# Expert stage start-up: slot rows regrouped into uneven packs, their loads split between the sync and gpsimd queues, normalisation interleaved with residuals, and TensorE kept busy during the scatter

A Trainium2 kernel in raw Bass, reviewed for correctness before it was run.

## The reference

~~~python
import numpy as np
import jax
import jax.numpy as jnp
def _softmax(x, axis=-1):
    return jax.nn.softmax(x, axis=axis)
def _gelu(x):
    return jax.nn.gelu(x, approximate=True)
def _silu(x):
    return jax.nn.silu(x)
def _sigmoid(x):
    return jax.nn.sigmoid(x)
def _layernorm(x, axis=-1, eps=1e-05):
    m = jnp.mean(x, axis=axis, keepdims=True)
    v = jnp.var(x, axis=axis, keepdims=True)
    return (x - m) / jnp.sqrt(v + eps)
def _scatter_add(tgt, idx, src, axis=0):
    return tgt.at[idx].add(src)
def _segment_sum(src, seg, n):
    return jax.ops.segment_sum(src, seg, n)
kernel_name = 'mk_flamingo_gated_d1_seqx_r8_bcef39'
def setup_inputs(seed: int=0):
    np.random.seed(seed)
    _w = jnp.asarray
    def _rec_inputs():
        import jax
        import jax.numpy as jnp
        _rk = jax.random.key(seed)
        x = 0.0001212 + 1 * jax.random.normal(jax.random.fold_in(_rk, 1), (8, 128, 128), jnp.float32)
        _lenS = 128 - jax.random.randint(jax.random.fold_in(_rk, 7), (8,), 0, max(1, 128 // 4) + 1, jnp.int32)
        _lenS2 = 128 - jax.random.randint(jax.random.fold_in(_rk, 8), (8,), 0, max(1, 128 // 4) + 1, jnp.int32)
        _ctx_1024P = jax.random.normal(jax.random.fold_in(_rk, 11), (8, 16, 128), jnp.float32)
        _ctx_1024c = jax.random.dirichlet(jax.random.fold_in(_rk, 511), 0.3 * jnp.ones((16,), jnp.float32), (8, 128))
        _ctx_1024t = jnp.einsum('bsk,bkd->bsd', _ctx_1024c, _ctx_1024P)
        _ctx_1024t = _ctx_1024t * jax.lax.rsqrt(jnp.mean(jnp.square(_ctx_1024t)) + 1e-12) * 0.953939
        ctx_1024 = -0.000125008 + 0.999885 * (_ctx_1024t + 0.3 * jax.random.normal(jax.random.fold_in(_rk, 611), (8, 128, 128), jnp.float32))
        _g = jax.random.normal(jax.random.fold_in(_rk, 9001), (2, 1), jnp.float32)
        _g = jnp.sign(_g) * jnp.maximum(jnp.abs(_g), 1.0) + (_g == 0) * 1.0
        g_xattn = _g[0]
        g_ffn = _g[1]
        return (x, ctx_1024, g_xattn, g_ffn)
    x, ctx_1024, g_xattn, g_ffn = _rec_inputs()
    def _L0_xattn_setup():
        import jax, jax.numpy as jnp
        import numpy as np
        B, L, D_MODEL, N_HEADS = (4, 1024, 128, 16)
        D_DEPTH = D_MODEL // N_HEADS
        def _split_heads(x):
            b, l, _ = x.shape
            return x.reshape(b, l, N_HEADS, D_DEPTH).transpose(0, 2, 1, 3)
        def _combine_heads(x):
            b, _, l, _ = x.shape
            return x.transpose(0, 2, 1, 3).reshape(b, l, D_MODEL)
        key = jax.random.key(seed)
        ks = jax.random.split(key, 8)
        s = 1.0 / np.sqrt(D_MODEL)
        return {'v': jax.random.normal(ks[0], (B, L, D_MODEL), dtype=jnp.float32), 'k': jax.random.normal(ks[1], (B, L, D_MODEL), dtype=jnp.float32), 'q': jax.random.normal(ks[2], (B, L, D_MODEL), dtype=jnp.float32), 'wq_w': jax.random.normal(ks[3], (D_MODEL, D_MODEL), dtype=jnp.float32) * s, 'wq_b': jnp.zeros((D_MODEL,), jnp.float32), 'wk_w': jax.random.normal(ks[4], (D_MODEL, D_MODEL), dtype=jnp.float32) * s, 'wk_b': jnp.zeros((D_MODEL,), jnp.float32), 'wv_w': jax.random.normal(ks[5], (D_MODEL, D_MODEL), dtype=jnp.float32) * s, 'wv_b': jnp.zeros((D_MODEL,), jnp.float32), 'wc_w': jax.random.normal(ks[6], (D_MODEL, D_MODEL), dtype=jnp.float32) * s, 'wc_b': jnp.zeros((D_MODEL,), jnp.float32)}
    _L0_xattn_all = _L0_xattn_setup()
    _L0_xattn_in = {k: v for k, v in _L0_xattn_all.items() if k in ('wq_w', 'wq_b', 'wk_w', 'wk_b', 'wv_w', 'wv_b', 'wc_w', 'wc_b')}
    del _L0_xattn_all
    def _L0_ffn_setup():
        import jax, jax.numpy as jnp
        import numpy as np
        B, S, D, E, F = (2, 256, 128, 8, 512)
        key = jax.random.key(seed)
        ks = jax.random.split(key, 4)
        return {'hidden_states': jax.random.normal(ks[0], (B, S, D), dtype=jnp.float32), 'Wr': jax.random.normal(ks[1], (D, E), dtype=jnp.float32) * (1.0 / np.sqrt(D)), 'W1': jax.random.normal(ks[2], (E, D, F), dtype=jnp.float32) * (1.0 / np.sqrt(D)), 'b1': jnp.zeros((E, F), dtype=jnp.float32), 'W2': jax.random.normal(ks[3], (E, F, D), dtype=jnp.float32) * (1.0 / np.sqrt(F)), 'b2': jnp.zeros((E, D), dtype=jnp.float32)}
    _L0_ffn_all = _L0_ffn_setup()
    _L0_ffn_in = {k: v for k, v in _L0_ffn_all.items() if k in ('Wr', 'W1', 'b1', 'W2', 'b2')}
    del _L0_ffn_all
    return {'x': x, 'ctx_1024': ctx_1024, 'g_xattn': g_xattn, 'g_ffn': g_ffn, 'L0_xattn_wq_w': _L0_xattn_in['wq_w'], 'L0_xattn_wq_b': _L0_xattn_in['wq_b'], 'L0_xattn_wk_w': _L0_xattn_in['wk_w'], 'L0_xattn_wk_b': _L0_xattn_in['wk_b'], 'L0_xattn_wv_w': _L0_xattn_in['wv_w'], 'L0_xattn_wv_b': _L0_xattn_in['wv_b'], 'L0_xattn_wc_w': _L0_xattn_in['wc_w'], 'L0_xattn_wc_b': _L0_xattn_in['wc_b'], 'L0_ffn_Wr': _L0_ffn_in['Wr'], 'L0_ffn_W1': _L0_ffn_in['W1'], 'L0_ffn_b1': _L0_ffn_in['b1'], 'L0_ffn_W2': _L0_ffn_in['W2'], 'L0_ffn_b2': _L0_ffn_in['b2']}
def reference(x, ctx_1024, g_xattn, g_ffn, L0_xattn_wq_w, L0_xattn_wq_b, L0_xattn_wk_w, L0_xattn_wk_b, L0_xattn_wv_w, L0_xattn_wv_b, L0_xattn_wc_w, L0_xattn_wc_b, L0_ffn_Wr, L0_ffn_W1, L0_ffn_b1, L0_ffn_W2, L0_ffn_b2):
    import jax
    import jax.numpy as jnp
    def _L0_xattn_ref(v, k, q, wq_w, wq_b, wk_w, wk_b, wv_w, wv_b, wc_w, wc_b):
        import jax, jax.numpy as jnp
        import numpy as np
        B, L, D_MODEL, N_HEADS = (4, 1024, 128, 16)
        D_DEPTH = D_MODEL // N_HEADS
        def _split_heads(x):
            b, l, _ = x.shape
            return x.reshape(b, l, N_HEADS, D_DEPTH).transpose(0, 2, 1, 3)
        def _combine_heads(x):
            b, _, l, _ = x.shape
            return x.transpose(0, 2, 1, 3).reshape(b, l, D_MODEL)
        q_heads = jax.nn.elu(_split_heads(q @ wq_w + wq_b)) + 1.0
        k_heads = jax.nn.elu(_split_heads(k @ wk_w + wk_b)) + 1.0
        v_heads = _split_heads(v @ wv_w + wv_b)
        k_cumsum = jnp.cumsum(k_heads, axis=1)
        attn_free = q_heads * (k_heads / k_cumsum) * v_heads
        return _combine_heads(attn_free) @ wc_w + wc_b
    def _L0_ffn_ref(hidden_states, Wr, W1, b1, W2, b2):
        import jax, jax.numpy as jnp
        import numpy as np
        B, S, D, E, F = (2, 256, 128, 8, 512)
        b, s, d = hidden_states.shape
        e = Wr.shape[1]
        x = hidden_states.reshape(b * s, d)
        router_logits = x @ Wr
        router_probs = jax.nn.softmax(router_logits, axis=-1)
        expert_idx = jnp.argmax(router_probs, axis=-1)
        p_max = jnp.max(router_probs, axis=-1, keepdims=True)
        def expert_mlp(w1, bb1, w2, bb2):
            h = jax.nn.gelu(x @ w1 + bb1, approximate=False)
            return h @ w2 + bb2
        outs = jax.vmap(expert_mlp)(W1, b1, W2, b2)
        onehot = jax.nn.one_hot(expert_idx, e, dtype=x.dtype)
        next_states = jnp.einsum('te,etd->td', onehot, outs)
        out = p_max * next_states
        return out.reshape(b, s, d)
    x = x + jnp.tanh(g_xattn[0]) * _L0_xattn_ref(ctx_1024, ctx_1024, _layernorm(x, axis=-1), L0_xattn_wq_w, L0_xattn_wq_b, L0_xattn_wk_w, L0_xattn_wk_b, L0_xattn_wv_w, L0_xattn_wv_b, L0_xattn_wc_w, L0_xattn_wc_b)
    x = x + jnp.tanh(g_ffn[0]) * _L0_ffn_ref(_layernorm(x, axis=-1), L0_ffn_Wr, L0_ffn_W1, L0_ffn_b1, L0_ffn_W2, L0_ffn_b2)
    return x
_drawn_inputs = setup_inputs
def setup_inputs(seed=0):
    import zlib
    import numpy as np
    out = dict(_drawn_inputs(seed))
    spreads = {'L0_xattn_wq_b': (0.0, 0.27),
     'L0_xattn_wk_b': (0.0, 0.34),
     'L0_xattn_wv_b': (0.0, 0.1),
     'L0_xattn_wc_b': (0.0, 0.1),
     'L0_ffn_b1': (0.0, 0.345),
     'L0_ffn_b2': (0.0, 0.1)}
    factors = {}
    for name, (base, spread) in spreads.items():
        noise = np.random.default_rng([zlib.crc32(name.encode()), seed]).standard_normal(out[name].shape)
        drawn = base * np.exp(spread * noise) if base else spread * noise
        out[name] = jnp.asarray(drawn.astype(out[name].dtype))
    for name, factor in factors.items():
        out[name] = (out[name] * factor).astype(out[name].dtype)
    return out
~~~

## The kernel before

This version passed the check below.

~~~python
from contextlib import ExitStack
import concourse.bass as bass
from concourse import mybir
ALU = mybir.AluOpType
ACT = mybir.ActivationFunctionType
F32 = mybir.dt.float32
BF16 = mybir.dt.bfloat16
I32 = mybir.dt.int32
U32 = mybir.dt.uint32
AX_X = mybir.AxisListType.X
P = 128
HEADS = 16
EPS = 1e-5
NO_TOKEN = 65535
def gated_block_kernel(nc, x, ctx, kq_params, vcr_params, expert_biases, w1, w2, out):
    B, S, D = x.shape
    E, _, F = w1.shape
    T = B * S
    NT = T // P
    NH = 2
    TH = NT // NH
    W = TH * P
    FC = F // P
    BLOCKS = (T + E * (P - 1)) // P
    RING = 3
    G = BLOCKS // RING
    MU, RS, GATE, ID, ROW = D, D + 1, D + 2, D + 3, D + 4
    NB = F + D
    BP, BROWS = 32, 72
    assert S == P and D == P and W == 512 and F == 512 and BLOCKS == G * RING and E == 8
    x_rows = x.rearrange("b p d -> p b d")
    ctx_rows = ctx.rearrange("b p d -> p b d")
    out_rows = out.rearrange("b p d -> (b p) d")
    NONE = E * T
    SLOTS = NONE + P
    COPIES = 5
    assert SLOTS % (P * COPIES) == 0
    slots = nc.dram_tensor("slots", (SLOTS, ROW), F32).ap()
    with ExitStack() as stack:
        def sb(name, shape, dt=F32):
            return stack.enter_context(nc.sbuf_tensor(name, shape, dt))
        def sem(name):
            return stack.enter_context(nc.semaphore(name))
        x_sb = sb("x_sb", [P, NT, D])
        c_sb = sb("c_sb", [P, NT, D])
        kq_sb = sb("kq_sb", [P, 2 * D + 4])
        wk_sb, wq_sb = kq_sb[:, 0:D], kq_sb[:, D:2 * D]
        bk_sb, bq_sb, g_sb = kq_sb[:, 2 * D:2 * D + 1], kq_sb[:, 2 * D + 1:2 * D + 2], kq_sb[:, 2 * D + 2:2 * D + 4]
        vcr_sb = sb("vcr_sb", [P, 3 * D + E + 1])
        wv_sb, wc_sb, wr_sb = vcr_sb[:, 0:D], vcr_sb[:, D:2 * D], vcr_sb[:, 2 * D:2 * D + E]
        bv_sb, bc_sb = vcr_sb[:, 2 * D + E:2 * D + E + 1], vcr_sb[:, 2 * D + E + 1:3 * D + E + 1]
        be_sb = sb("be_sb", [BROWS, NB])
        w2_sb = sb("w2_sb", [P, E, FC, D])
        diff = sb("diff", [P, P])
        ident = sb("ident", [P, P])
        diff_i = sb("diff_i", [P, P], I32)
        depth_diff = sb("depth_diff", [P, P], I32)
        same_depth = sb("same_depth", [P, P])
        minus_half = sb("minus_half", [P, TH])
        head_sum = sb("head_sum", [P, P])
        before = sb("before", [P, P], BF16)
        ones = sb("ones", [P, P], BF16)
        rev = sb("rev", [P, E])
        ediff = sb("ediff", [P, E, E])
        not_later = sb("not_later", [P, E, E])
        first_slot = sb("first_slot", [P, BLOCKS])
        row_no = sb("row_no", [BROWS, 1], I32)
        row_low = sb("row_low", [BROWS, 1], I32)
        row_e = sb("row_e", [BROWS, 1])
        expert_slot = sb("expert_slot", [1, TH, E], BF16)
        no_rows = sb("no_rows", [P, SLOTS // P // COPIES * ROW], U32)
        stats = sb("stats", [P, NT, 6])
        mv = sb("mv", [P, NT, 2])
        xn = sb("xn", [P, NT, D])
        tg = sb("tg", [P, 2])
        xb = sb("xb", [P, NT, D])
        cT, xnT, kexp, krelu, qexp, qrelu, kf, qf, inv, share, qk, attn = (
            sb(n, [P, T]) for n in ("cT", "xnT", "kexp", "krelu", "qexp", "qrelu", "kf", "qf", "inv", "share", "qk", "attn"))
        gated_bc = sb("gated_bc", [P, D])
        rows = sb("rows", [P, NT, ROW])
        stats2 = sb("stats2", [P, NT, 6])
        xn2 = sb("xn2", [P, NT, D])
        xn2T = sb("xn2T", [P, T])
        top = sb("top", [P, NT])
        below = sb("below", [P, NT, E])
        expo = sb("expo", [P, NT, E])
        total = sb("total", [P, NT])
        pmax = sb("pmax", [P, NT])
        hit = sb("hit", [P, NT, E])
        score = sb("score", [P, NT, E])
        best = sb("best", [P, NT])
        onehot = sb("onehot", [P, NT, E], BF16)
        padded = sb("padded", [P, E], I32)
        room = sb("room", [P, E], I32)
        eprod = sb("eprod", [P, E, E])
        stop_of = sb("stop_of", [P, E])
        passed = sb("passed", [P, BLOCKS, E])
        eb_f = sb("eb_f", [P, BLOCKS])
        b_select = sb("b_select", [BROWS, BLOCKS], BF16)
        eb = sb("eb", [1, BLOCKS], I32)
        placed = sb("placed", [P, NT, E])
        pos_f = sb("pos_f", [P, NT])
        room_before = sb("room_before", [1, BLOCKS, E])
        used_before = sb("used_before", [1, BLOCKS])
        slot_sum = sb("slot_sum", [1, BLOCKS])
        start_f = sb("start_f", [1, BLOCKS])
        start = sb("start", [1, BLOCKS], I32)
        pos = sb("pos", [P, NT], I32)
        b_parts = sb("b_parts", [BROWS, NB], BF16)
        b_mid = sb("b_mid", [BROWS, NB], BF16)
        b_rest = sb("b_rest", [BROWS, NB])
        slot_rows = sb("slot_rows", [P, BLOCKS, ROW])
        sx = sb("sx", [P, BLOCKS, D])
        sxT = sb("sxT", [P, BLOCKS, P])
        w1_sb = sb("w1_sb", [P, RING, F])
        hid = sb("hid", [P, RING, FC, P])
        gelu_warm = sb("gelu_warm", [P, 1])
        res = sb("res", [P, BLOCKS, D])
        ps = [stack.enter_context(nc.psum_tensor(f"ps{i}", [P, 512], F32)) for i in range(8)]
        x_in = [sem(f"x_in{h}") for h in range(NH)]
        c_in = [sem(f"c_in{h}") for h in range(NH)]
        kq_in, vcr_in, be_in, w2_in = sem("kq_in"), sem("vcr_in"), sem("be_in"), sem("w2_in")
        slots_cleared, slots_written = sem("slots_cleared"), sem("slots_written")
        rows_in = [sem(f"rows_in{g}") for g in range(G)]
        w1_in = [sem(f"w1_in{u}") for u in range(RING)]
        stored = sem("stored")
        diff_made, ident_made, masks_made, ones_made, norow_made, ids_made, iotas_made = (
            sem(n) for n in ("diff_made", "ident_made", "masks_made", "ones_made", "norow_made", "ids_made", "iotas_made"))
        half_made, eps_done, eps2_done = sem("half_made"), sem("eps_done"), sem("eps2_done")
        inv_done, row_made, bsel_done, gbc_done = sem("inv_done"), sem("row_made"), sem("bsel_done"), sem("gbc_done")
        share1_done, qk1_done = sem("share1_done"), sem("qk1_done")
        depth_made, earlier_made = sem("depth_made"), sem("earlier_made")
        (st_done, mv_done, rstd_done, xn_done, cT_ps, cT_done, xnT_ps, xnT_done, k_ps, q_ps, v_ps, sum_ps,
         k_act, q_act, kf_done, qf_done, share_done, qk_done, attn_done, tg_done, xb_done, y_ps, x1_done) = (
            sem(n) for n in ("st_done", "mv_done", "rstd_done", "xn_done", "cT_ps", "cT_done", "xnT_ps", "xnT_done",
                             "k_ps", "q_ps", "v_ps", "sum_ps", "k_act", "q_act", "kf_done", "qf_done",
                             "share_done", "qk_done", "attn_done", "tg_done", "xb_done", "y_ps", "x1_done"))
        (st2_done, mv2_done, rstd2_done, xn2_done, xn2T_ps, xn2T_done, logit_ps, logit_done, top_done, below_done,
         expo_done, total_done, pmax_done, gate_done, hit_done, score_done, best_done, onehot_done, count_ps,
         route_step, eb_done, place_done, pos_done) = (
            sem(n) for n in ("st2_done", "mv2_done", "rstd2_done", "xn2_done", "xn2T_ps", "xn2T_done", "logit_ps",
                             "logit_done", "top_done", "below_done", "expo_done", "total_done", "pmax_done",
                             "gate_done", "hit_done", "score_done", "best_done", "onehot_done", "count_ps",
                             "route_step", "eb_done", "place_done", "pos_done"))
        bpart_done, brest_done, rank_ps, start_done, eslot_made, sx_done, sxT_ps, sxT_done, h_ps, hid_done, e_ps, res_done = (
            sem(n) for n in ("bpart_done", "brest_done", "rank_ps", "start_done", "eslot_made", "sx_done", "sxT_ps", "sxT_done", "h_ps", "hid_done", "e_ps", "res_done"))
        block = stack.enter_context(nc.Block())
        @block.sync
        def _(sp):
            for h in range(NH):
                t = slice(h * TH, (h + 1) * TH)
                sp.dma_start(c_sb[:, t, :], ctx_rows[:, t, :]).then_inc(c_in[h], 16)
                sp.dma_start(x_sb[:, t, :], x_rows[:, t, :]).then_inc(x_in[h], 16)
            sp.dma_start(be_sb[:], expert_biases).then_inc(be_in, 16)
            sp.wait_ge(norow_made, 1)
            sp.dma_start(slots.rearrange("(p c b) r -> p c (b r)", p=P, c=COPIES),
                         no_rows[:].bitcast(F32).unsqueeze(1).broadcast_to([P, COPIES, SLOTS // P // COPIES * ROW]))\
              .then_inc(slots_cleared, 16)
            sp.dma_start(w2_sb[:], w2.rearrange("e (c p) d -> p e c d", p=P)).then_inc(w2_in, 16)
            def load_w1(b, u, used):
                e = sp.value_load(eb[0:1, bass.ds(b, 1)], min_val=0, max_val=E - 1)
                if used is not None:
                    sp.wait_ge(h_ps, used)
                sp.dma_start(w1_sb[:, u, :], w1[bass.ds(e, 1), :, :].rearrange("o d f -> d (o f)")).then_inc(w1_in[u], 16)
            sp.wait_ge(eb_done, 1)
            for u in range(RING):
                load_w1(u, u, None)
            sp.wait_ge(start_done, 1)
            sp.wait_ge(slots_written, 16 * NT)
            for b in range(BLOCKS):
                first = sp.value_load(start[0:1, b:b + 1], min_val=0, max_val=NONE)
                sp.dma_start(slot_rows[:, b, :], slots[bass.ds(first, P), :]).then_inc(rows_in[b // RING], 16)
            with sp.Fori(1, G) as i:
                for u in range(RING):
                    load_w1(RING * i + u, u, RING * i + u - (RING - 1))
        @block.gpsimd
        def _(pool):
            pool.iota(diff[:], [[1, P]], base=P, channel_multiplier=-1,
                      allow_small_or_imprecise_dtypes=True).then_inc(diff_made, 1)
            pool.memset(minus_half[:], -0.5).then_inc(half_made, 1)
            pool.memset(no_rows[:], NO_TOKEN).then_inc(norow_made, 1)
            pool.memset(ones[:], 1.0).then_inc(ones_made, 1)
            pool.iota(rows[:, :, ID].bitcast(I32), [[P, NT]], base=0, channel_multiplier=1).then_inc(ids_made, 1)
            def rstd(h, var, var_done, eps_done, done):
                pool.wait_ge(var_done, (h + 1) * TH)
                pool.tensor_scalar(var, var, EPS, None, ALU.add).then_inc(eps_done, 1)
                pool.wait_ge(eps_done, h + 1)
                pool.tensor_tensor(var, var, minus_half[:], ALU.pow).then_inc(done, 1)
            pool.wait_ge(half_made, 1)
            for h in range(NH):
                rstd(h, mv[:, h * TH:(h + 1) * TH, 1], mv_done, eps_done, rstd_done)
            pool.iota(rev[:], [[-1, E]], base=E, channel_multiplier=0,
                      allow_small_or_imprecise_dtypes=True).then_inc(iotas_made, 1)
            pool.iota(ediff[:], [[1, E], [-1, E]], base=0, channel_multiplier=0,
                      allow_small_or_imprecise_dtypes=True).then_inc(iotas_made, 1)
            pool.iota(first_slot[:], [[P, BLOCKS]], base=0, channel_multiplier=0,
                      allow_small_or_imprecise_dtypes=True).then_inc(iotas_made, 1)
            pool.iota(expert_slot[:], [[0, TH], [T, E]], base=0, channel_multiplier=0,
                      allow_small_or_imprecise_dtypes=True).then_inc(eslot_made, 1)
            pool.iota(row_no[:], [[0, 1]], base=0, channel_multiplier=1).then_inc(iotas_made, 1)
            pool.wait_ge(vcr_in, 16)
            pool.wait_ge(tg_done, 1)
            pool.tensor_scalar(gated_bc[:], bc_sb, tg[:, 0:1], None, ALU.mult).then_inc(gbc_done, 1)
            pool.wait_ge(gbc_done, 1)
            for h in range(NH):
                ts = slice(h * TH, (h + 1) * TH)
                pool.tensor_tensor(xb[:, ts, :], x_sb[:, ts, :], gated_bc[:].unsqueeze(1).broadcast_to([P, TH, D]),
                                   ALU.add).then_inc(xb_done, 1)
            s = slice(0, W)
            pool.wait_ge(inv_done, 1)
            pool.tensor_tensor(share[:, s], kf[:, s], inv[:, s], ALU.mult).then_inc(share_done, 1)
            pool.wait_ge(share_done, 1)
            pool.wait_ge(qf_done, 1)
            pool.tensor_tensor(qk[:, s], qf[:, s], share[:, s], ALU.mult).then_inc(qk_done, 1)
            pool.wait_ge(be_in, 16)
            pool.wait_ge(bpart_done, 1)
            pool.tensor_tensor(b_rest[:], be_sb[:], b_parts[:], ALU.subtract).then_inc(brest_done, 1)
            pool.wait_ge(brest_done, 1)
            pool.wait_ge(bpart_done, 2)
            pool.tensor_tensor(b_parts[2 * BP:BROWS, :], b_rest[2 * BP:BROWS, :], b_mid[2 * BP:BROWS, :],
                               ALU.subtract).then_inc(brest_done, 1)
            pool.wait_ge(brest_done, 2)
            for h in range(NH):
                rstd(h, rows[:, h * TH:(h + 1) * TH, RS], mv2_done, eps2_done, rstd2_done)
            pool.wait_ge(slots_cleared, 16)
            pool.wait_ge(ids_made, 1)
            for t in range(NT):
                if t % TH == 0:
                    pool.wait_ge(gate_done, t // TH + 1)
                    pool.wait_ge(pos_done, t // TH + 1)
                pool.indirect_dma_start(
                    out=slots, out_offset=bass.IndirectOffsetOnAxis(ap=pos[:, t:t + 1].bitcast(U32), axis=0),
                    in_=rows[:, t, :], in_offset=None).then_inc(slots_written, 16)
            for b in range(BLOCKS):
                pool.wait_ge(res_done, b + 1)
                pool.indirect_dma_start(
                    out=out_rows,
                    out_offset=bass.IndirectOffsetOnAxis(ap=slot_rows[:, b, ID:ID + 1].bitcast(U32), axis=0),
                    in_=res[:, b, :], in_offset=None, bounds_check=T - 1, oob_is_err=False).then_inc(stored, 16)
            pool.wait_ge(stored, 16 * BLOCKS)
        @block.scalar
        def _(act):
            act.dma_start(kq_sb[:], kq_params).then_inc(kq_in, 16)
            act.dma_start(vcr_sb[:], vcr_params).then_inc(vcr_in, 16)
            def copy_ct(h):
                act.wait_ge(cT_ps, h + 1)
                act.activation(cT[:, h * W:(h + 1) * W], ps[4 * h][:], ACT.Copy).then_inc(cT_done, 1)
            def elu_parts(h, ready, bank, exp, relu, bias, done):
                s = slice(h * W, (h + 1) * W)
                act.wait_ge(ready, h + 1)
                act.activation(exp[:, s], bank[:], ACT.Exp, bias=bias).then_inc(done, 1)
                act.activation(relu[:, s], bank[:], ACT.Relu, bias=bias).then_inc(done, 1)
            def copy_xnt(h):
                act.wait_ge(xnT_ps, h + 1)
                act.activation(xnT[:, h * W:(h + 1) * W], ps[4 * h + 1][:], ACT.Copy).then_inc(xnT_done, 1)
            act.wait_ge(kq_in, 16)
            act.activation(tg[:], g_sb, ACT.Tanh).then_inc(tg_done, 1)
            copy_ct(0)
            copy_ct(1)
            elu_parts(0, k_ps, ps[2], kexp, krelu, bk_sb, k_act)
            copy_xnt(0)
            elu_parts(1, k_ps, ps[6], kexp, krelu, bk_sb, k_act)
            copy_xnt(1)
            elu_parts(0, q_ps, ps[3], qexp, qrelu, bq_sb, q_act)
            elu_parts(1, q_ps, ps[7], qexp, qrelu, bq_sb, q_act)
            act.wait_ge(be_in, 16)
            act.activation(b_parts[:], be_sb[:], ACT.Copy).then_inc(bpart_done, 1)
            act.wait_ge(brest_done, 1)
            act.activation(b_mid[:], b_rest[:], ACT.Copy).then_inc(bpart_done, 1)
            act.activation(b_parts[BP:2 * BP, :], b_rest[BP:2 * BP, :], ACT.Copy).then_inc(bpart_done, 1)
            def copy_xn2t(h):
                act.wait_ge(xn2T_ps, h + 1)
                act.activation(xn2T[:, h * W:(h + 1) * W], ps[4 * h + 3][:], ACT.Copy).then_inc(xn2T_done, 1)
            def exp_below(h):
                ts = slice(h * TH, (h + 1) * TH)
                act.wait_ge(below_done, h + 1)
                act.activation(expo[:, ts, :], below[:, ts, :], ACT.Exp).then_inc(expo_done, 1)
            copy_xn2t(0)
            copy_xn2t(1)
            exp_below(0)
            exp_below(1)
            act.wait_ge(expo_done, NH)
            act.activation(gelu_warm[:], expo[:, 0, 0:1], ACT.Gelu)
            def copy_sxt(g):
                act.wait_ge(sxT_ps, g + 1)
                act.activation(sxT[:, g * RING:(g + 1) * RING, :],
                               ps[6 + g % 2][:, 0:RING * P].rearrange("p (b s) -> p b s", s=P),
                               ACT.Copy).then_inc(sxT_done, 1)
            def gelu(b, u, read):
                act.wait_ge(h_ps, b + 1)
                if read is not None:
                    act.wait_ge(e_ps, read)
                act.activation(hid[:, u, :, :], ps[u][:].rearrange("p (c s) -> p c s", c=FC),
                               ACT.Gelu).then_inc(hid_done, 1)
            copy_sxt(0)
            for u in range(RING):
                gelu(u, u, None)
                copy_sxt(u + 1)
            for u in range(RING):
                gelu(RING + u, u, u + 1)
                if u == 0:
                    copy_sxt(G - 1)
            with act.Fori(2, G) as i:
                for u in range(RING):
                    gelu(RING * i + u, u, RING * i + u - (RING - 1))
        @block.vector
        def _(dve):
            dve.wait_ge(diff_made, 1)
            dve.tensor_scalar(ident[:], diff[:], float(P), None, ALU.is_equal).then_inc(ident_made, 1)
            dve.tensor_copy(diff_i[:], diff[:]).then_inc(depth_made, 1)
            dve.tensor_scalar(before[:], diff[:], float(P), None, ALU.is_gt).then_inc(masks_made, 1)
            dve.wait_ge(depth_made, 1)
            dve.tensor_scalar(depth_diff[:], diff_i[:], D // HEADS - 1, None, ALU.bitwise_and).then_inc(depth_made, 1)
            dve.wait_ge(depth_made, 2)
            dve.tensor_scalar(same_depth[:], depth_diff[:], 0.0, None, ALU.is_equal).then_inc(depth_made, 1)
            dve.wait_ge(depth_made, 3)
            dve.scalar_tensor_tensor(head_sum[:], diff[:], float(P), same_depth[:], ALU.is_ge, ALU.mult).then_inc(masks_made, 1)
            def mean_var(h, src, stats, pair, st_done, mv_done):
                for t in range(h * TH, (h + 1) * TH):
                    dve.bn_stats(stats[:, t, :], src[:, t, 0:D]).then_inc(st_done, 1)
                for t in range(h * TH, (h + 1) * TH):
                    dve.wait_ge(st_done, t + 1)
                    dve.bn_aggr(pair[:, t, :], stats[:, t, :]).then_inc(mv_done, 1)
            def normalise(h, src, pair, dst, rstd_done, done):
                dve.wait_ge(rstd_done, h + 1)
                for t in range(h * TH, (h + 1) * TH):
                    last = dve.tensor_scalar(dst[:, t, :], src[:, t, 0:D], pair[:, t, 0:1], pair[:, t, 1:2],
                                             ALU.subtract, ALU.mult)
                last.then_inc(done, 1)
            for h in range(NH):
                dve.wait_ge(x_in[h], 16)
                mean_var(h, x_sb, stats, mv, st_done, mv_done)
            normalise(0, x_sb, mv, xn, rstd_done, xn_done)
            normalise(1, x_sb, mv, xn, rstd_done, xn_done)
            def elu_sum(dst, exp, relu, h, arrived, done):
                s = slice(h * W, (h + 1) * W)
                dve.wait_ge(arrived, 2 * h + 2)
                dve.scalar_tensor_tensor(dst[:, s], exp[:, s], 1.0, relu[:, s], ALU.min, ALU.add).then_inc(done, 1)
            elu_sum(kf, kexp, krelu, 0, k_act, kf_done)
            elu_sum(kf, kexp, krelu, 1, k_act, kf_done)
            for h in range(NH):
                dve.wait_ge(sum_ps, h + 1)
                dve.reciprocal(inv[:, h * W:(h + 1) * W], ps[4 * h][:]).then_inc(inv_done, 1)
                elu_sum(qf, qexp, qrelu, h, q_act, qf_done)
            dve.wait_ge(iotas_made, 4)
            dve.tensor_scalar(not_later[:], ediff[:], 0.0, None, ALU.is_ge).then_inc(earlier_made, 1)
            dve.tensor_scalar(row_low[:], row_no[:], E - 1, None, ALU.bitwise_and).then_inc(row_made, 1)
            dve.wait_ge(row_made, 1)
            dve.tensor_copy(row_e[:], row_low[:]).then_inc(row_made, 1)
            s = slice(W, T)
            dve.wait_ge(inv_done, 2)
            dve.tensor_tensor(share[:, s], kf[:, s], inv[:, s], ALU.mult).then_inc(share1_done, 1)
            dve.wait_ge(share1_done, 1)
            dve.wait_ge(qf_done, 2)
            dve.tensor_tensor(qk[:, s], qf[:, s], share[:, s], ALU.mult).then_inc(qk1_done, 1)
            for h, ready in enumerate((qk_done, qk1_done)):
                s = slice(h * W, (h + 1) * W)
                dve.wait_ge(v_ps, h + 1)
                dve.wait_ge(ready, 1)
                dve.scalar_tensor_tensor(attn[:, s], ps[4 * h + 1][:], bv_sb, qk[:, s], ALU.add, ALU.mult).then_inc(attn_done, 1)
            pair2 = rows[:, :, MU:MU + 2]
            for h in range(NH):
                ts = slice(h * TH, (h + 1) * TH)
                dve.wait_ge(y_ps, h + 1)
                dve.wait_ge(xb_done, h + 1)
                dve.scalar_tensor_tensor(rows[:, ts, 0:D], ps[4 * h + 2][:].rearrange("p (t d) -> p t d", d=D), tg[:, 0:1],
                                         xb[:, ts, :], ALU.mult, ALU.add).then_inc(x1_done, 1)
                dve.wait_ge(x1_done, h + 1)
                mean_var(h, rows, stats2, pair2, st2_done, mv2_done)
            for h in range(NH):
                normalise(h, rows, pair2, xn2, rstd2_done, xn2_done)
            te = [P, TH, E]
            def choose(h):
                ts = slice(h * TH, (h + 1) * TH)
                logit = ps[4 * h][:, 0:TH * E].rearrange("p (t e) -> p t e", e=E)
                dve.wait_ge(logit_ps, h + 1)
                dve.reduce_max(top[:, ts], logit, AX_X).then_inc(top_done, 1)
                dve.wait_ge(top_done, h + 1)
                dve.tensor_tensor(hit[:, ts, :], logit, top[:, ts].unsqueeze(2).broadcast_to(te),
                                  ALU.is_equal).then_inc(hit_done, 1)
                dve.tensor_tensor(below[:, ts, :], logit, top[:, ts].unsqueeze(2).broadcast_to(te),
                                  ALU.subtract).then_inc(below_done, 1)
                dve.wait_ge(hit_done, h + 1)
                dve.tensor_tensor(score[:, ts, :], hit[:, ts, :], rev[:].unsqueeze(1).broadcast_to(te),
                                  ALU.mult).then_inc(score_done, 1)
                dve.wait_ge(score_done, h + 1)
                dve.reduce_max(best[:, ts], score[:, ts, :], AX_X).then_inc(best_done, 1)
                dve.wait_ge(best_done, h + 1)
                dve.tensor_tensor(onehot[:, ts, :], score[:, ts, :], best[:, ts].unsqueeze(2).broadcast_to(te),
                                  ALU.is_equal).then_inc(onehot_done, 1)
            def gates(h):
                ts = slice(h * TH, (h + 1) * TH)
                dve.wait_ge(expo_done, h + 1)
                dve.reduce_sum(total[:, ts], expo[:, ts, :], AX_X).then_inc(total_done, 1)
                dve.wait_ge(total_done, h + 1)
                dve.reciprocal(pmax[:, ts], total[:, ts]).then_inc(pmax_done, 1)
                dve.wait_ge(pmax_done, h + 1)
                dve.tensor_scalar(rows[:, ts, GATE], pmax[:, ts], tg[:, 1:2], None, ALU.mult).then_inc(gate_done, 1)
            def positions(h):
                ts = slice(h * TH, (h + 1) * TH)
                rank = ps[4 * h + 1][:, 0:TH * E].rearrange("p (t e) -> p t e", e=E)
                dve.wait_ge(rank_ps, h + 1)
                dve.tensor_tensor(placed[:, ts, :], rank, onehot[:, ts, :], ALU.mult).then_inc(place_done, 1)
                dve.wait_ge(place_done, 2 * h + 1)
                dve.reduce_sum(pos_f[:, ts], placed[:, ts, :], AX_X).then_inc(place_done, 1)
                dve.wait_ge(place_done, 2 * h + 2)
                dve.tensor_copy(pos[:, ts], pos_f[:, ts]).then_inc(pos_done, 1)
            for h in range(NH):
                choose(h)
                gates(h)
                positions(h)
            dve.wait_ge(count_ps, 1)
            dve.tensor_scalar(padded[:], ps[0][:, 0:E], float(P - 1), None, ALU.add).then_inc(route_step, 1)
            dve.wait_ge(route_step, 1)
            dve.tensor_scalar(room[:], padded[:], 7, 7, ALU.logical_shift_right, ALU.logical_shift_left).then_inc(route_step, 1)
            dve.wait_ge(route_step, 2)
            dve.wait_ge(earlier_made, 1)
            dve.tensor_tensor(eprod[:], not_later[:], room[:].unsqueeze(1).broadcast_to([P, E, E]), ALU.mult).then_inc(route_step, 1)
            dve.wait_ge(route_step, 3)
            dve.reduce_sum(stop_of[:], eprod[:], AX_X).then_inc(route_step, 1)
            be = [P, BLOCKS, E]
            dve.wait_ge(route_step, 4)
            dve.tensor_tensor(passed[:], stop_of[:].unsqueeze(1).broadcast_to(be),
                              first_slot[:].unsqueeze(2).broadcast_to(be), ALU.is_le).then_inc(route_step, 1)
            dve.wait_ge(route_step, 5)
            dve.reduce_sum(eb_f[:], passed[:], AX_X).then_inc(route_step, 1)
            dve.tensor_tensor(room_before[:], passed[0:1, :, :], room[0:1, :].unsqueeze(1).broadcast_to([1, BLOCKS, E]),
                              ALU.mult).then_inc(route_step, 1)
            dve.wait_ge(route_step, 6)
            dve.tensor_scalar(eb[:], eb_f[0:1, :], float(E - 1), None, ALU.min).then_inc(eb_done, 1)
            dve.wait_ge(route_step, 7)
            dve.reduce_sum(used_before[:], room_before[:], AX_X).then_inc(route_step, 1)
            dve.scalar_tensor_tensor(slot_sum[:], eb_f[0:1, :], float(T), first_slot[0:1, :], ALU.mult, ALU.add).then_inc(route_step, 1)
            dve.wait_ge(route_step, 9)
            dve.tensor_tensor(start_f[:], slot_sum[:], used_before[:], ALU.subtract).then_inc(route_step, 1)
            dve.wait_ge(route_step, 10)
            dve.tensor_scalar(start[:], start_f[:], float(NONE), None, ALU.min).then_inc(start_done, 1)
            dve.wait_ge(row_made, 2)
            dve.tensor_scalar(b_select[:], eb_f[0:BROWS, :], row_e[:], None, ALU.is_equal).then_inc(bsel_done, 1)
            for g in range(G):
                dve.wait_ge(rows_in[g], 16 * RING)
                for b in range(g * RING, (g + 1) * RING):
                    last = dve.tensor_scalar(sx[:, b, :], slot_rows[:, b, 0:D], slot_rows[:, b, MU:MU + 1],
                                             slot_rows[:, b, RS:RS + 1], ALU.subtract, ALU.mult)
                last.then_inc(sx_done, 1)
            with dve.Fori(0, G) as i:
                for u in range(RING):
                    b = RING * i + u
                    dve.wait_ge(e_ps, b + 1)
                    dve.scalar_tensor_tensor(res[:, bass.ds(b, 1), :].rearrange("p o d -> p (o d)"), ps[3 + u][:, 0:D],
                                             slot_rows[:, bass.ds(b, 1), GATE],
                                             slot_rows[:, bass.ds(b, 1), 0:D].rearrange("p o d -> p (o d)"),
                                             ALU.mult, ALU.add).then_inc(res_done, 1)
        @block.tensor
        def _(pe):
            def turn(dst, src):
                return pe.transpose(dst, src, ident[:])
            pe.wait_ge(ident_made, 1)
            def turn_c(h):
                pe.wait_ge(c_in[h], 16)
                for t in range(TH):
                    mm = turn(ps[4 * h][:, t * P:(t + 1) * P], c_sb[:, h * TH + t, :])
                mm.then_inc(cT_ps, 1)
            def turn_xn(h):
                pe.wait_ge(xn_done, h + 1)
                for t in range(TH):
                    mm = turn(ps[4 * h + 1][:, t * P:(t + 1) * P], xn[:, h * TH + t, :])
                mm.then_inc(xnT_ps, 1)
            def keys(h):
                pe.wait_ge(cT_done, h + 1)
                pe.matmul(ps[4 * h + 2][:], wk_sb, cT[:, h * W:(h + 1) * W], start=True, stop=True).then_inc(k_ps, 1)
            def queries(h):
                pe.wait_ge(xnT_done, h + 1)
                pe.matmul(ps[4 * h + 3][:], wq_sb, xnT[:, h * W:(h + 1) * W], start=True, stop=True).then_inc(q_ps, 1)
            def sums(h):
                pe.wait_ge(kf_done, h + 1)
                pe.matmul(ps[4 * h][:], head_sum[:], kf[:, h * W:(h + 1) * W], start=True, stop=True).then_inc(sum_ps, 1)
            def values(h):
                pe.matmul(ps[4 * h + 1][:], wv_sb, cT[:, h * W:(h + 1) * W], start=True, stop=True).then_inc(v_ps, 1)
            turn_c(0)
            pe.wait_ge(kq_in, 16)
            keys(0)
            turn_c(1)
            turn_xn(0)
            keys(1)
            pe.wait_ge(masks_made, 2)
            sums(0)
            turn_xn(1)
            queries(0)
            sums(1)
            queries(1)
            pe.wait_ge(vcr_in, 16)
            values(0)
            values(1)
            for h in range(NH):
                pe.wait_ge(attn_done, h + 1)
                for t in range(TH):
                    mm = pe.matmul(ps[4 * h + 2][:, t * P:(t + 1) * P], attn[:, (h * TH + t) * P:(h * TH + t + 1) * P],
                                   wc_sb, start=True, stop=True)
                mm.then_inc(y_ps, 1)
            def turn_xn2(h):
                pe.wait_ge(xn2_done, h + 1)
                for t in range(TH):
                    mm = turn(ps[4 * h + 3][:, t * P:(t + 1) * P], xn2[:, h * TH + t, :])
                mm.then_inc(xn2T_ps, 1)
            def logits(h):
                pe.wait_ge(xn2T_done, h + 1)
                for t in range(TH):
                    mm = pe.matmul(ps[4 * h][:, t * E:(t + 1) * E], xn2T[:, (h * TH + t) * P:(h * TH + t + 1) * P],
                                   wr_sb, start=True, stop=True)
                mm.then_inc(logit_ps, 1)
            def ranks(h):
                R = ps[4 * h + 1]
                a, z = h * TH, (h + 1) * TH
                pe.wait_ge(onehot_done, h + 1)
                pe.matmul(R[:, 0:TH * E], ones[0:1, :], expert_slot[:].rearrange("o t e -> o (t e)"), start=True, stop=False)
                for t in range(z - 1):
                    to = max(t + 1 - a, 0)
                    pe.matmul(R[:, to * E:TH * E].rearrange("p (t e) -> p t e", e=E), ones[:],
                              onehot[:, t:t + 1, :].broadcast_to([P, TH - to, E]),
                              start=False, stop=False, skip_group_check=True)
                pe.matmul(R[:, 0:TH * E], before[:], onehot[:, a:z, :].rearrange("p t e -> p (t e)"),
                          start=False, stop=True).then_inc(rank_ps, 1)
            turn_xn2(0)
            turn_xn2(1)
            logits(0)
            logits(1)
            pe.wait_ge(ones_made, 1)
            pe.wait_ge(eslot_made, 1)
            ranks(0)
            ranks(1)
            for t in range(NT):
                mm = pe.matmul(ps[0][:, 0:E], ones[:], onehot[:, t, :], start=(t == 0), stop=(t == NT - 1))
            mm.then_inc(count_ps, 1)
            def turn_sx(g):
                pe.wait_ge(sx_done, g + 1)
                if g >= 2:
                    pe.wait_ge(sxT_done, g - 1)
                for j in range(RING):
                    mm = turn(ps[6 + g % 2][:, j * P:(j + 1) * P], sx[:, g * RING + j, :])
                mm.then_inc(sxT_ps, 1)
            def hidden(b, u, nth):
                pe.wait_ge(w1_in[u], 16 * nth)
                for c in range(FC):
                    to = ps[u][:, c * P:(c + 1) * P]
                    pe.matmul(to, b_parts[:, c * P:(c + 1) * P], b_select[:, bass.ds(b, 1)].broadcast_to([BROWS, P]),
                              start=True, stop=False)
                    mm = pe.matmul(to, w1_sb[:, u, c * P:(c + 1) * P],
                                   sxT[:, bass.ds(b, 1), :].rearrange("p o s -> p (o s)"), start=False, stop=True)
                mm.then_inc(h_ps, 1)
            def expert(b):
                return pe.value_load(eb[0:1, bass.ds(b, 1)], min_val=0, max_val=E - 1)
            def result(b, u, e, read):
                to = ps[3 + u][:, 0:D]
                if read is not None:
                    pe.wait_ge(res_done, read)
                pe.matmul(to, b_select[:, bass.ds(b, 1)].broadcast_to([BROWS, P]), b_parts[:, F:NB],
                          start=True, stop=False)
                pe.wait_ge(hid_done, b + 1)
                for c in range(FC):
                    mm = pe.matmul(to, hid[:, u, c, :], w2_sb[:, bass.ds(e, 1), c, :].rearrange("p o d -> p (o d)"),
                                   start=False, stop=(c == FC - 1))
                mm.then_inc(e_ps, 1)
            pe.wait_ge(eb_done, 1)
            pe.wait_ge(bsel_done, 1)
            pe.wait_ge(bpart_done, 3)
            pe.wait_ge(brest_done, 2)
            pe.wait_ge(w2_in, 16)
            turn_sx(0)
            pe.wait_ge(sxT_done, 1)
            hidden(0, 0, 1)
            for b in range(2 * RING):
                e = expert(b)
                if (b + 1) % RING == 0:
                    pe.wait_ge(sxT_done, (b + 1) // RING + 1)
                hidden(b + 1, (b + 1) % RING, (b + 1) // RING + 1)
                result(b, b % RING, e, b - (RING - 1) if b >= RING else None)
                if b + 1 < G:
                    turn_sx(b + 1)
            pe.wait_ge(sxT_done, G)
            with pe.Fori(2, G - 1) as i:
                for u in range(RING):
                    b = RING * i + u
                    e = expert(b)
                    hidden(b + 1, (u + 1) % RING, i + 1 + (u + 1) // RING)
                    result(b, u, e, b - (RING - 1))
            for b in range(BLOCKS - RING, BLOCKS):
                e = expert(b)
                if b + 1 < BLOCKS:
                    hidden(b + 1, (b + 1) % RING, G)
                result(b, b % RING, e, b - (RING - 1))
_OUTS = [((8, 128, 128), 'float32')]
def kernel(**inputs):
    import numpy as _np
    import concourse.bacc as _bacc
    from concourse import mybir as _mybir
    from concourse.bass_utils import run_bass_kernel_spmd as _run
    a = {name: _np.asarray(value) for name, value in inputs.items()}
    P = 128
    def rows(v):
        return _np.broadcast_to(v, (P, v.shape[-1]))
    def column(v):
        return v.reshape(P, 1)
    biases = _np.concatenate([a['L0_ffn_b1'], a['L0_ffn_b2']], axis=1)
    spaced = _np.zeros((72, biases.shape[1]), biases.dtype)
    for part in range(3):
        spaced[32 * part:32 * part + 8] = biases
    laid = {
        'x': a['x'],
        'ctx': a['ctx_1024'],
        'kq_params': _np.concatenate([a['L0_xattn_wk_w'], a['L0_xattn_wq_w'], column(a['L0_xattn_wk_b']),
                                      column(a['L0_xattn_wq_b']), rows(a['g_xattn']), rows(a['g_ffn'])], axis=1),
        'vcr_params': _np.concatenate([a['L0_xattn_wv_w'], a['L0_xattn_wc_w'], a['L0_ffn_Wr'],
                                       column(a['L0_xattn_wv_b']), rows(a['L0_xattn_wc_b'])], axis=1),
        'expert_biases': spaced,
        'w1': a['L0_ffn_W1'],
        'w2': a['L0_ffn_W2'],
    }
    nc = _bacc.Bacc("TRN2", target_bir_lowering=False, num_devices=1)
    arrays, args = {}, []
    for name, value in laid.items():
        value = _np.ascontiguousarray(value)
        arrays[f"in_{name}_dram"] = value
        args.append(nc.dram_tensor(f"in_{name}_dram", value.shape, _mybir.dt.from_np(value.dtype),
                                   kind="ExternalInput").ap())
    for i, (shape, dtype) in enumerate(_OUTS):
        dt = _mybir.dt.from_np(_np.dtype(dtype))
        args.append(nc.dram_tensor(f"out_{i}_dram", shape, dt, kind="ExternalOutput").ap())
    gated_block_kernel(nc, *args)
    r = _run(nc, [arrays], core_ids=[0])
    return r.results[0]["out_0_dram"]
~~~

## The change

The change shortens the gap between routing and the expert matmuls. The first slot block becomes a pack of its own, so its load, normalisation, transpose and first hidden matmul start without waiting for two further blocks. The sync queue reads its six start registers ahead of its wait for the scatter and loads blocks 0 to 5, while gpsimd loads the other nine. The last two normalisations move between the first residuals, and TensorE runs throwaway matmuls paced by the scatter so that its clock is up when the expert work begins.

~~~diff
--- before.py
+++ after.py
@@ -23,8 +23,11 @@
     FC = F // P
     BLOCKS = (T + E * (P - 1)) // P
     RING = 3
     G = BLOCKS // RING
+    PACKS = [(0, 1), (1, RING)] + [(RING * g, RING * (g + 1)) for g in range(1, G)]
+    WARM = 5
+    AHEAD = 2 * RING
     MU, RS, GATE, ID, ROW = D, D + 1, D + 2, D + 3, D + 4
     NB = F + D
     BP, BROWS = 32, 72
     assert S == P and D == P and W == 512 and F == 512 and BLOCKS == G * RING and E == 8
@@ -120,9 +123,9 @@
         x_in = [sem(f"x_in{h}") for h in range(NH)]
         c_in = [sem(f"c_in{h}") for h in range(NH)]
         kq_in, vcr_in, be_in, w2_in = sem("kq_in"), sem("vcr_in"), sem("be_in"), sem("w2_in")
         slots_cleared, slots_written = sem("slots_cleared"), sem("slots_written")
-        rows_in = [sem(f"rows_in{g}") for g in range(G)]
+        rows_in = [sem(f"rows_in{p}") for p in range(len(PACKS))]
         w1_in = [sem(f"w1_in{u}") for u in range(RING)]
         stored = sem("stored")
         diff_made, ident_made, masks_made, ones_made, norow_made, ids_made, iotas_made = (
             sem(n) for n in ("diff_made", "ident_made", "masks_made", "ones_made", "norow_made", "ids_made", "iotas_made"))
@@ -143,8 +146,10 @@
                              "gate_done", "hit_done", "score_done", "best_done", "onehot_done", "count_ps",
                              "route_step", "eb_done", "place_done", "pos_done"))
         bpart_done, brest_done, rank_ps, start_done, eslot_made, sx_done, sxT_ps, sxT_done, h_ps, hid_done, e_ps, res_done = (
             sem(n) for n in ("bpart_done", "brest_done", "rank_ps", "start_done", "eslot_made", "sx_done", "sxT_ps", "sxT_done", "h_ps", "hid_done", "e_ps", "res_done"))
+        def pack_of(b):
+            return next(p for p, (a, z) in enumerate(PACKS) if a <= b < z)
         block = stack.enter_context(nc.Block())
         @block.sync
         def _(sp):
             for h in range(NH):
@@ -165,12 +170,12 @@
             sp.wait_ge(eb_done, 1)
             for u in range(RING):
                 load_w1(u, u, None)
             sp.wait_ge(start_done, 1)
+            firsts = [sp.value_load(start[0:1, b:b + 1], min_val=0, max_val=NONE) for b in range(AHEAD)]
             sp.wait_ge(slots_written, 16 * NT)
-            for b in range(BLOCKS):
-                first = sp.value_load(start[0:1, b:b + 1], min_val=0, max_val=NONE)
-                sp.dma_start(slot_rows[:, b, :], slots[bass.ds(first, P), :]).then_inc(rows_in[b // RING], 16)
+            for b in range(AHEAD):
+                sp.dma_start(slot_rows[:, b, :], slots[bass.ds(firsts[b], P), :]).then_inc(rows_in[pack_of(b)], 16)
             with sp.Fori(1, G) as i:
                 for u in range(RING):
                     load_w1(RING * i + u, u, RING * i + u - (RING - 1))
         @block.gpsimd
@@ -230,8 +235,13 @@
                     pool.wait_ge(pos_done, t // TH + 1)
                 pool.indirect_dma_start(
                     out=slots, out_offset=bass.IndirectOffsetOnAxis(ap=pos[:, t:t + 1].bitcast(U32), axis=0),
                     in_=rows[:, t, :], in_offset=None).then_inc(slots_written, 16)
+            pool.wait_ge(start_done, 1)
+            pool.wait_ge(slots_written, 16 * NT)
+            for b in range(AHEAD, BLOCKS):
+                first = pool.value_load(start[0:1, b:b + 1], min_val=0, max_val=NONE)
+                pool.dma_start(slot_rows[:, b, :], slots[bass.ds(first, P), :]).then_inc(rows_in[pack_of(b)], 16)
             for b in range(BLOCKS):
                 pool.wait_ge(res_done, b + 1)
                 pool.indirect_dma_start(
                     out=out_rows,
@@ -280,27 +290,29 @@
             exp_below(0)
             exp_below(1)
             act.wait_ge(expo_done, NH)
             act.activation(gelu_warm[:], expo[:, 0, 0:1], ACT.Gelu)
-            def copy_sxt(g):
-                act.wait_ge(sxT_ps, g + 1)
-                act.activation(sxT[:, g * RING:(g + 1) * RING, :],
-                               ps[6 + g % 2][:, 0:RING * P].rearrange("p (b s) -> p b s", s=P),
+            def copy_sxt(p):
+                a, z = PACKS[p]
+                act.wait_ge(sxT_ps, p + 1)
+                act.activation(sxT[:, a:z, :],
+                               ps[6 + p % 2][:, 0:(z - a) * P].rearrange("p (b s) -> p b s", s=P),
                                ACT.Copy).then_inc(sxT_done, 1)
             def gelu(b, u, read):
                 act.wait_ge(h_ps, b + 1)
                 if read is not None:
                     act.wait_ge(e_ps, read)
                 act.activation(hid[:, u, :, :], ps[u][:].rearrange("p (c s) -> p c s", c=FC),
                                ACT.Gelu).then_inc(hid_done, 1)
             copy_sxt(0)
+            copy_sxt(1)
             for u in range(RING):
                 gelu(u, u, None)
-                copy_sxt(u + 1)
+                copy_sxt(u + 2)
             for u in range(RING):
                 gelu(RING + u, u, u + 1)
                 if u == 0:
-                    copy_sxt(G - 1)
+                    copy_sxt(len(PACKS) - 1)
             with act.Fori(2, G) as i:
                 for u in range(RING):
                     gelu(RING * i + u, u, RING * i + u - (RING - 1))
         @block.vector
@@ -436,22 +448,30 @@
             dve.wait_ge(route_step, 10)
             dve.tensor_scalar(start[:], start_f[:], float(NONE), None, ALU.min).then_inc(start_done, 1)
             dve.wait_ge(row_made, 2)
             dve.tensor_scalar(b_select[:], eb_f[0:BROWS, :], row_e[:], None, ALU.is_equal).then_inc(bsel_done, 1)
-            for g in range(G):
-                dve.wait_ge(rows_in[g], 16 * RING)
-                for b in range(g * RING, (g + 1) * RING):
+            def normalise_slots(p):
+                a, z = PACKS[p]
+                dve.wait_ge(rows_in[p], 16 * (z - a))
+                for b in range(a, z):
                     last = dve.tensor_scalar(sx[:, b, :], slot_rows[:, b, 0:D], slot_rows[:, b, MU:MU + 1],
                                              slot_rows[:, b, RS:RS + 1], ALU.subtract, ALU.mult)
                 last.then_inc(sx_done, 1)
-            with dve.Fori(0, G) as i:
+            def residual(b, u):
+                dve.wait_ge(e_ps, b + 1)
+                dve.scalar_tensor_tensor(res[:, bass.ds(b, 1), :].rearrange("p o d -> p (o d)"), ps[3 + u][:, 0:D],
+                                         slot_rows[:, bass.ds(b, 1), GATE],
+                                         slot_rows[:, bass.ds(b, 1), 0:D].rearrange("p o d -> p (o d)"),
+                                         ALU.mult, ALU.add).then_inc(res_done, 1)
+            for p in range(len(PACKS) - 2):
+                normalise_slots(p)
+            for u in range(RING):
+                residual(u, u)
+                if u < 2:
+                    normalise_slots(len(PACKS) - 2 + u)
+            with dve.Fori(1, G) as i:
                 for u in range(RING):
-                    b = RING * i + u
-                    dve.wait_ge(e_ps, b + 1)
-                    dve.scalar_tensor_tensor(res[:, bass.ds(b, 1), :].rearrange("p o d -> p (o d)"), ps[3 + u][:, 0:D],
-                                             slot_rows[:, bass.ds(b, 1), GATE],
-                                             slot_rows[:, bass.ds(b, 1), 0:D].rearrange("p o d -> p (o d)"),
-                                             ALU.mult, ALU.add).then_inc(res_done, 1)
+                    residual(RING * i + u, u)
         @block.tensor
         def _(pe):
             def turn(dst, src):
                 return pe.transpose(dst, src, ident[:])
@@ -531,14 +551,15 @@
             ranks(1)
             for t in range(NT):
                 mm = pe.matmul(ps[0][:, 0:E], ones[:], onehot[:, t, :], start=(t == 0), stop=(t == NT - 1))
             mm.then_inc(count_ps, 1)
-            def turn_sx(g):
-                pe.wait_ge(sx_done, g + 1)
-                if g >= 2:
-                    pe.wait_ge(sxT_done, g - 1)
-                for j in range(RING):
-                    mm = turn(ps[6 + g % 2][:, j * P:(j + 1) * P], sx[:, g * RING + j, :])
+            def turn_sx(p):
+                a, z = PACKS[p]
+                pe.wait_ge(sx_done, p + 1)
+                if p >= 2:
+                    pe.wait_ge(sxT_done, p - 1)
+                for b in range(a, z):
+                    mm = turn(ps[6 + p % 2][:, (b - a) * P:(b - a + 1) * P], sx[:, b, :])
                 mm.then_inc(sxT_ps, 1)
             def hidden(b, u, nth):
                 pe.wait_ge(w1_in[u], 16 * nth)
                 for c in range(FC):
@@ -565,20 +586,24 @@
             pe.wait_ge(bsel_done, 1)
             pe.wait_ge(bpart_done, 3)
             pe.wait_ge(brest_done, 2)
             pe.wait_ge(w2_in, 16)
+            for tiles in range(TH, NT + 1):
+                pe.wait_ge(slots_written, 16 * tiles)
+                for _ in range(WARM):
+                    pe.matmul(ps[3][:], ones[0:BROWS, :], b_parts[:, 0:512], start=True, stop=True)
             turn_sx(0)
             pe.wait_ge(sxT_done, 1)
             hidden(0, 0, 1)
+            turn_sx(1)
             for b in range(2 * RING):
                 e = expert(b)
-                if (b + 1) % RING == 0:
-                    pe.wait_ge(sxT_done, (b + 1) // RING + 1)
+                pe.wait_ge(sxT_done, pack_of(b + 1) + 1)
                 hidden(b + 1, (b + 1) % RING, (b + 1) // RING + 1)
                 result(b, b % RING, e, b - (RING - 1) if b >= RING else None)
-                if b + 1 < G:
-                    turn_sx(b + 1)
-            pe.wait_ge(sxT_done, G)
+                if b + 2 < len(PACKS):
+                    turn_sx(b + 2)
+            pe.wait_ge(sxT_done, len(PACKS))
             with pe.Fori(2, G - 1) as i:
                 for u in range(RING):
                     b = RING * i + u
                     e = expert(b)
~~~

## The check

The check is the build for the chip, then a run in the instruction-level simulator with its race detector on. The run must end, and the outputs must be finite and agree with the reference within bounds. The ways it can end:

A. it passes
B. a data race: two accesses to the same memory (SBUF, PSUM or DRAM) that nothing orders, a PSUM bank conflict among them
C. a semaphore race: a wait that different increments can meet, or an increment or clear that is not ordered with a wait and can change what the wait sees
D. deadlock or hang: instructions wait on each other for ever, whether the build finds the cycle, the simulator stops, or the run times out
E. NaN or inf turns up in an output or on the way
F. wrong values: finite, but they differ from the reference by more than the check allows
G. a read of memory that was never written or still holds another tile's data, or an access out of bounds
H. the build refuses the kernel: no space, an operand or instruction that the hardware rules do not allow, or a check of the builder such as low-precision accumulation
I. the chip stops the program with an error

## The review, before the run

The sizes are NT = 8, TH = 4, BLOCKS = 15, RING = 3, G = 5, AHEAD = 6. PACKS is (0,1), (1,3), (3,6), (6,9), (9,12), (12,15), so there are six packs.

**rows_in.** Packs 0 to 2 are issued by sync and packs 3 to 5 by gpsimd. AHEAD falls on a pack boundary, so no semaphore mixes two queues. DVE waits for `16 * (z - a)`, which is 16, 32 and then 48. Each is the full total of that semaphore, so the waits are unambiguous.

**slots in DRAM.** Both loaders wait for `slots_written, 16 * NT` = 128, the full total, and for `start_done`. The largest start is 8192 and 8192 + 128 = 8320 = SLOTS, so reads stay inside.

**sxT banks.** `turn_sx(p)` reuses `ps[6 + p % 2]` and waits `sxT_done, p - 1`, which is exactly the copy of pack p-2. The earlier readers of ps[6] and ps[7] finished before `xn2_done` and `xn2T_done`, which PE has already waited for.

**Deadlock, traced.**
- ACT runs copies 0 and 1, gelu 0, copy 2, gelu 1, copy 3, gelu 2, copy 4, gelu 3, copy 5.
- PE issues turns 0 and 1 before the loop, then turns 2, 3, 4 and 5 at the ends of trips b = 0, 1, 2 and 3.
- Result 1 needs gelu 1, which needs copy 2, whose turn came at the end of trip 0. Results 2, 3 and 4 close the same way.
- Turn 4 needs `sx_done` 5, which follows residual 0 and `e_ps` 1. Turn 5 needs residual 1 and `e_ps` 2. Both are already produced.
- Result 5 waits `res_done` 3, and residual 2 follows normalisation 5, which needs only gpsimd loads. No cycle appears.

**hid, w1 and result banks.** The ring waits are unchanged: gelu 3 waits `e_ps` 1, result 3 waits `res_done` 1, and load 3 waits `h_ps` 1. The DVE loop now starts at 1, and residuals 0 to 2 are unrolled, giving 15 in total.

**Warm matmuls, data.** `ones[0:BROWS, :]` and `b_parts[:, 0:512]` are bf16 with 72 partitions from partition 0, and both are fully written. `ones_made`, `bpart_done` 3 and `brest_done` 2 are waited for earlier. The output ps[3] was last read by `copy_xn2t(0)`, and `logits(0)` waited `xn2T_done`. The next writer is `result(0)` on PE with start=True. PSUM writes by PE land in issue order, so values are unaffected.

**Warm matmuls, pacing.** This place deserves the least trust. PE executes `pe.wait_ge(slots_written, 16 * tiles)` for tiles 4 to 8, that is 64, 80, 96, 112 and 128. Gpsimd issues eight indirect DMAs that all increment this one semaphore. Between them it waits only for `gate_done` and `pos_done`, never for a completion.

DMAs 4 to 7 can therefore be in flight while 0 to 3 are unfinished. The value 64 can come from DMAs 0 to 3, or from 0, 1, 2 and 4, or from pieces of several.

The Trainium skill's "DMA: Bandwidth & Descriptors" page states that DMAs of one queue are not ordered in completion, and that two in flight on one semaphore make an intermediate count ambiguous. Only the wait at 128 is definite.

No data depends on the four lower waits, so numerics survive. A detector that checks semaphores themselves can still reject them. The old code had no such wait: x_in, c_in, w1_in and rows_in are split per slot, and slots_written was waited for only at its total. If the detector takes one gpsimd queue as completing in order, the version passes.

**Build.** Six live start registers on sync, nine sequential ones on gpsimd and one extra semaphore look affordable. Gpsimd may issue plain DMAs. `bass.ds` with a Python integer is already used on PE.

**Numerics.** The arithmetic per block is the same; only grouping and order change.

Chances: A 0.37, B 0.04, C 0.50, D 0.03, E 0.01, F 0.01, G 0.01, H 0.02, I 0.01.

Forecast: C

## The result

The version failed with a semaphore race.

~~~text
SemaphoreRace: PE (I-1018) waits for semaphore $109 slots_written >= 64, which can be met by Pool (I-316) (incremented it to 16), Pool (I-319) (incremented it to 32), Pool (I-322) (incremented it to 48), Pool (I-325) (incremented it to 64) and also by Pool (I-330) (incremented it to 80), Pool (I-333) (incremented it to 96), Pool (I-336) (incremented it to 112), Pool (I-339) (incremented it to 128): on hardware the wait may pass after either.
~~~

## The repair

A later version passed the same check. Against the failing version:

~~~diff
--- before.py
+++ after.py
@@ -25,7 +25,7 @@
     RING = 3
     G = BLOCKS // RING
     PACKS = [(0, 1), (1, RING)] + [(RING * g, RING * (g + 1)) for g in range(1, G)]
-    WARM = 5
+    WARM = 4
     AHEAD = 2 * RING
     MU, RS, GATE, ID, ROW = D, D + 1, D + 2, D + 3, D + 4
     NB = F + D
@@ -587,10 +587,13 @@
             pe.wait_ge(bpart_done, 3)
             pe.wait_ge(brest_done, 2)
             pe.wait_ge(w2_in, 16)
-            for tiles in range(TH, NT + 1):
-                pe.wait_ge(slots_written, 16 * tiles)
+            def keep_warm(arrived, count):
+                pe.wait_ge(arrived, count)
                 for _ in range(WARM):
                     pe.matmul(ps[3][:], ones[0:BROWS, :], b_parts[:, 0:512], start=True, stop=True)
+            keep_warm(w1_in[0], 16)
+            keep_warm(w1_in[1], 16)
+            keep_warm(slots_written, 16 * NT)
             turn_sx(0)
             pe.wait_ge(sxT_done, 1)
             hidden(0, 0, 1)
~~~

## Which parts matter

Each of these was run through the same check:

- only the part of the repair at lines 28 to 28 (from `WARM = 5`) of the failing version: failed with a semaphore race, as before
- only the part of the repair at lines 590 to 594 (from `for tiles in range(TH, NT + 1):`) of the failing version: passed the check

## Why

**The fault.** The cause is the new wait in TensorE's warm-up loop:

`for tiles in range(TH, NT + 1):`
`pe.wait_ge(slots_written, 16 * tiles)`

With TH = 4 and NT = 8 the waits are for 64, 80, 96, 112 and 128. The tool names the first of them, the one for 64.

**Who increments it.** Gpsimd's scatter loop `for t in range(NT):` issues eight indirect DMAs, each with `.then_inc(slots_written, 16)`. In issue order they take the count to 16, 32, 48, 64, 80, 96, 112 and 128, for t = 0 to 7. These are the eight Pool entries of the message: I-316 to I-325 for t = 0 to 3 and I-330 to I-339 for t = 4 to 7.

**Why 64 is ambiguous.** Before t = 0 and t = 4 the loop waits for `gate_done` and `pos_done`, which DVE raises. It never waits for `slots_written` until all eight are issued. Nor does any of the eight depend on TensorE having passed its wait for 64, since `ranks(1)` stands earlier in TensorE's code.

So all eight can be in flight while TensorE stands at that wait. As the Trainium skill's page "DMA: Bandwidth & Descriptors" explains, a transfer's 16 increments come from engines that finish independently, and later transfers can fill an earlier one's count. The first sixty-four increments may therefore include some from the later four while some of the first four's are still missing. The message says this with "can be met by" four DMAs "and also by" the other four.

By the same reasoning 80, 96 and 112 are ambiguous, though the tool printed only the wait for 64. The wait for 128 is the sum of all eight, so it has only one meaning. Sync and gpsimd use that total, and the repair keeps it on TensorE.

**What the repair does.** The part that replaces the loop passed alone, so it decides the matter. The change of `WARM` from 5 to 4 failed alone with a semaphore race, so it has nothing to do with the fault.

The new pacing is `keep_warm(w1_in[0], 16)`, `keep_warm(w1_in[1], 16)` and `keep_warm(slots_written, 16 * NT)`.

- Each `w1_in[u]` gets a single first load of 16. The next load on the same semaphore is issued in sync's `with sp.Fori(1, G) as i:` only after `sp.wait_ge(h_ps, used)`.
- For i = 1 that wait is for `h_ps` 1 when u = 0 and 2 when u = 1.
- `h_ps` is raised by `hidden`, whose first call stands after the warm-up in TensorE's code. Each 16 can thus come only from the first load.

This is a cure, not a way to quiet the check. Every remaining warm-up wait can be met by one set of increments.

**What is not settled.** No run shows which of the waits for 80, 96 and 112 would be reported if 64 alone were removed. Deleting the four partial waits and keeping the one at 128 should also pass (not run). The runs give no times, so nothing shows how well either pacing keeps the array's clock up.

## On a chip

On a chip the wait could pass on a different set of transfers, as the DMA page of the skill supports, but by the code it should not change the outputs. The warm-up matmuls read only `ones` and `b_parts`, both waited for earlier, and write `ps[3]`, which `result(0)` starts afresh on the same engine, while the loads that need the scattered rows wait for the full 128. The harm would be at most in when the warm-up runs; no chip run is shown.

## The review in hindsight

The review forecast C and named the line that the tool then reported. The deciding step was to list the thresholds 64, 80, 96, 112 and 128 and look for a completion wait between the eight scatters: "Between them it waits only for `gate_done` and `pos_done`, never for a completion." It then concluded "Only the wait at 128 is definite", and the repair keeps just that threshold on `slots_written`.

It also kept two questions apart: that no data hangs on the lower waits, and that the check judges semaphores in their own right. Its remaining doubt, "If the detector takes one gpsimd queue as completing in order, the version passes", is answered by the message: the detector does not.

The places it called safe, namely the packs, the `sxT` banks, the trip-by-trip deadlock trace and the start registers, are borne out. The later version keeps all of them and passed.

## What to carry to other kernels

When a change adds a wait on an existing DMA semaphore, list every transfer that increments it and ask which of them can be in flight at that wait. A partial count is ambiguous where a later transfer can be issued before the counted ones have completed; there, wait for the full total, or use a semaphore whose next increment is held back by the waiter's own progress. This holds even for a wait that only paces work and guards no data, since the check rejected such a wait here.
